# A change to a kernel

A Trainium2 kernel in raw Bass. Each change is traced through the code before it is run; then its result is given, and at the end why.

## The inputs

From the reference program:

~~~python
kernel_name = 'mk_decoder_postln_d1_seqx_r8_f940e2'
~~~

The reference program's inputs, by name, type and shape:

~~~text
x: float32 [16, 128, 256]
fside_S2_0: float32 [128]
ctx_2048: float32 [16, 128, 256]
L0_attn_wq: float32 [256, 256]
L0_attn_wk: float32 [256, 256]
L0_attn_wv: float32 [256, 256]
L0_attn_wo: float32 [256, 256]
L0_attn_fq1_w: float32 [16, 16]
L0_attn_fq1_b: float32 [16]
L0_attn_fq2_w: float32 [16, 16]
L0_attn_fq2_b: float32 [16]
L0_attn_fk1_w: float32 [16, 16]
L0_attn_fk1_b: float32 [16]
L0_attn_fk2_w: float32 [16, 16]
L0_attn_fk2_b: float32 [16]
L0_attn_norm_w: float32 [16]
L0_xattn_k: float32 [16, 256]
L0_ffn_gate_W_packed: int32 [2048, 128]
L0_ffn_gate_scales: float32 [2048, 8]
L0_ffn_up_W_packed: int32 [2048, 128]
L0_ffn_up_scales: float32 [2048, 8]
L0_ffn_down_W_packed: int32 [256, 1024]
L0_ffn_down_scales: float32 [256, 64]
~~~

## The kernel

This version passes the check below. Parts that the changes do not touch are left out, as marked.

~~~python
import concourse.bass as bass
from concourse import mybir
from contextlib import ExitStack
F32 = mybir.dt.float32
F32R = mybir.dt.float32r
I32 = mybir.dt.int32
F16 = mybir.dt.float16
ALU = mybir.AluOpType
ACT = mybir.ActivationFunctionType
AX = mybir.AxisListType
P = 128
B, S, D = 16, 128, 256
H, DK = 16, 16
NB = 4
G = B // NB
T = NB * S
KT = D // P
HT = 8
CH, CI = 16, 8
F = 2048
NT = F // P
# ... lines 22 to 24 left out
NU_S = KT * NB
# ... lines 26 to 28 left out
def count(eng, sem, per_group, g, k):
    value = per_group * g + k
    if isinstance(value, int) and value <= 0:
        return
    eng.wait_ge(sem, value)
def nothing(*_):
    pass
def decoder_layer(nc, x, xT, ctx, ctxT, wq, wk, wvT, woT, fT, bias, skip, toep,
# ... lines 37 to 40 left out
    xT_v = xT.rearrange("(k p) t -> p k t", p=P)
    ctxT_v = ctxT.rearrange("(k p) t -> p k t", p=P)
    with ExitStack() as stack:
        def sb(name, shape, dt=F32):
            return stack.enter_context(nc.sbuf_tensor(name, shape, dt))
        def sem(name):
            return stack.enter_context(nc.semaphore(name))
        fold_hi = sb("fold_hi", [P, 4, KT, D], F32R)
        fold_lo = sb("fold_lo", [P, 4, KT, D], F32R)
# ... lines 50 to 64 left out
        with ExitStack() as early:
            def sbe(name, shape, dt=F32):
                return early.enter_context(nc.sbuf_tensor(name, shape, dt))
            wv_sb = sbe("wv_sb", [P, KT, D])
            xT_sb = sbe("xT_sb", [P, KT, T])
# ... lines 70 to 73 left out
        xT_hi = sb("xT_hi", [P, KT, T], F32R)
        x_sb = sb("x_sb", [P, NB, D])
        ctxT_sb = sb("ctxT_sb", [P, KT, T])
        res_sb = ctxT_sb[:].rearrange("p k (b t) -> p (k b t)", b=NB).rearrange("p (b f) -> p b f", f=D)
        gate_q = sb("gate_q", [P, 2, T])
# ... lines 79 to 81 left out
        qT_sb = sb("qT_sb", [P, KT, T])
        rms_sb = x1T_sb = qT_sb
        kT_sb = sb("kT_sb", [P, KT, T])
# ... lines 85 to 93 left out
        x2_sb = sb("x2_sb", [P, NB, D])
        qbd = sb("qbd", [P, 4, T])
# ... lines 96 to 98 left out
        front_ps = stack.enter_context(nc.psum_tensor("front_bank", [P, 4, T], F32))
        psum = [None] * 4 + [stack.enter_context(nc.psum_tensor(f"bank{i}", [P, T], F32)) for i in range(4, 8)]
        fb = [front_ps[:, i, :] for i in range(4)]
        def o_part(mt):
            return front_ps[:, :, 256 + mt * S:256 + (mt + 1) * S]
        def factor_part(mt):
            return front_ps[:, :, mt * S:(mt + 1) * S]
        def by_seq(tile, mt):
# ... lines 107 to 112 stand in the diff
        ld_fold, ld_wo, ld_factors, ld_small, ld_xT, ld_x, ld_ctxT, ld_ctx, stored = sems(
            "ld_fold", "ld_wo", "ld_factors", "ld_small", "ld_xT", "ld_x", "ld_ctxT", "ld_ctx", "stored")
        ld_w = sems("ld_w_even", "ld_w_odd")
        ld_toep = sems(*[f"ld_toep{i}" for i in range(NTOEP)])
        fold_mm, proj_mm, v_mm, s_mm, o_mm, ms_mm, rT_mm, wo_mm, x1T_mm = sems(
            "fold_mm", "proj_mm", "v_mm", "s_mm", "o_mm", "ms_mm", "rT_mm", "wo_mm", "x1T_mm")
        y_mm, cT_mm, skip_mm, x2T_mm, gate_mm, up_mm, down_mm = sems(
            "y_mm", "cT_mm", "skip_mm", "x2T_mm", "gate_mm", "up_mm", "down_mm")
        foldhi_ready, foldlo_ready, wvhi_ready, wvlo_ready, xhi_ready, xlo_ready = sems(
            "foldhi_ready", "foldlo_ready", "wvhi_ready", "wvlo_ready", "xhi_ready", "xlo_ready")
        q2_ready, v_ready, sq_ready, wide_ready, rT_ready, x1T_ready = sems(
            "q2_ready", "v_ready", "sq_ready", "wide_ready", "rT_ready", "x1T_ready")
        x2hi_ready, gelu_ready, ihi_ready, whi_ready = sems(
            "x2hi_ready", "gelu_ready", "ihi_ready", "whi_ready")
        dve_const, bd_ready, qk_ready, sm_ready, on_ready, z_ready, conv_ready = sems(
            "dve_const", "bd_ready", "qk_ready", "sm_ready", "on_ready", "z_ready", "conv_ready")
        ms_ready, newton_step, rms_ready, half_ready, sk_ready, x2lo_ready, inter_ready, ilo_ready = sems(
            "ms_ready", "newton_step", "rms_ready", "half_ready", "sk_ready", "x2lo_ready", "inter_ready", "ilo_ready")
        shifted, masked, deq_ready, wlo_ready = sems("shifted", "masked", "deq_ready", "wlo_ready")
        y_ready, st_ready, mv_ready, ve_ready, ln_ready = (
            sems(*[f"{n}{i}" for i in (1, 2, 3)]) for n in ("y_ready", "st_ready", "mv_ready", "ve_ready", "ln_ready"))
# ... lines 134 to 144 left out
        x2T_hi = sb("x2T_hi", [P, 2, T], F32R)
# ... lines 146 to 168 left out
        slots[7] = [("factor", 0), pause, pause]
        slots[8] = [("outproj", 0), ("outproj", 1), pause]
        slots[9] = [("norm", 0), pause, ("x1T", 0)]
# ... lines 172 to 174 left out
        last_slots = [[] for _ in range(NT)]
# ... lines 176 to 181 left out
        last_slots[13], last_slots[14], last_slots[15] = join[0:3], join[3:6], [("norm2", 0)]
        def stages(g, s, third):
            now = (last_slots if g == G - 1 else slots)[s]
            cut = ((0, 0, 0, 0), (0, 1, 1, 1), (0, 1, 2, 2), (0, 1, 2, 3), (0, 1, 2, 4), (0, 1, 3, 5))[len(now)]
# ... lines 186 to 192 stand in the diff
        def is_last(g):
            return g == G - 1
# ... lines 195 to 201 stand in the diff
                for _ in range(times):
                    for n in pieces:
                        unpack(n)
                        break
            def run(g, stages):
                for name, k in stages:
                    if name in front:
                        front[name](g, k)
            def slot(prev, g, s, times=(0, 0, 0)):
                for i, part in enumerate((gate, up, down)):
                    beside(times[i])
                    part(prev, s)
                    if g is not None:
                        run(g, stages(g, s, i))
            beside(START)
            turn(None, None, 0, lambda pair: beside(1))
            for s in range(NT):
                for stage in slots[s]:
# ... lines 220 to 226 stand in the diff
                turn(g - 2, g - 1, g)
                for s in range(NT):
                    slot(g - 1, g, s)
            turn(G - 2, G - 1, None)
            for s in range(NT):
                slot(G - 1, None, s)
            finish()
        def spread_waits(eng, g, u):
            mt, b = u // NB, u % NB
            count(eng, qk_ready, 4, g, 2 * mt + 1)
            if u >= 4:
                count(eng, s_mm, NU_S, g, u - 3)
            elif u < 2:
                count(eng, y_mm, 16, g, 0)
                count(eng, conv_ready, 16, g, 0)
            return mt, b
# ... lines 243 to 266 stand in the diff
                sp.dma_start(raw_w[:, u % 2, :], codes[:, c * QC:(c + 1) * QC]).then_inc(ld_w[u % 2], 16)
                src = scales[:, c * QC:(c + 1) * QC].unsqueeze(1).broadcast_to([HT, P // HT, QC])
                sp.dma_start(raw_s[:, u % 2, :], src).then_inc(ld_w[u % 2], 16)
            fetch(0)
# ... lines 271 to 281 stand in the diff
                pair = slice(2 * j, 2 * j + 2)
                at = (G - 1) * NB + 2 * j
                sp.dma_start(out_v[:, at:at + 2, :], res_sb[:, pair]).then_inc(last_stored, 16)
            sp.wait_ge(stored, 16 * (G - 1))
            sp.wait_ge(last_stored, 32)
        @block.gpsimd
        def _(pool):
# ... lines 289 to 295 left out
            masks = ((head_one, HT, DK), (skip_mat, CH, CI))
# ... lines 297 to 313 left out
            def spread(g, u):
                mt, b = spread_waits(pool, g, u)
                nc.gpsimd.tensor_tensor(q_two[:, u % 4, 0:2],
                                        qT_sb[:, mt, b * S:(b + 1) * S].unsqueeze(1).broadcast_to([P, 2, S]),
                                        half_sel[:].unsqueeze(2).broadcast_to([P, 2, S]),
                                        ALU.mult).then_inc(spread_ready[1], 1)
            def score(g, u):
                if u + 2 < NU_S and u % 2:
                    spread(g, u + 2)
            def norm(g, _):
# ... lines 324 to 338 left out
            def products(g, h):
# ... lines 340 to 344 left out
                for kt in range(KT):
# ... lines 346 to 349 left out
                    nc.gpsimd.tensor_tensor(pairs(kv_sb, h % 2)[:, kt], v_i, c_j, ALU.mult).then_inc(kv_ready, 1)
            def turn(done, prev, g, beside=nothing):
                if prev is not None and not is_last(prev):
                    rstd(prev, 1)
                if g is not None:
                    for pair in range(4):
                        beside(pair)
                    spread(g, 1)
                if done is not None:
                    rstd(done, 2)
                    at = done * NB if isinstance(done, int) else pool.snap(done * NB)
                    count(pool, res_ready, NB, done, NB)
                    pool.dma_start(out_v[:, bass.ds(at, NB), :], res_sb).then_inc(stored, 16)
# ... lines 363 to 367 left out
        def _(act):
            def split_x(g):
                for kt in range(KT):
                    count(act, ld_xT, 16, g, 16)
                    nc.scalar.activation(xT_hi[:, kt, :], xT_sb[:, kt, :], ACT.Copy)\
                        .then_inc(xhi_ready, 1)
# ... lines 374 to 378 left out
            for i in range(4):
                if i == 2:
                    split_x(0)
                act.wait_ge(fold_mm, i + 1)
                nc.scalar.activation(fold_hi[:, i].rearrange("p k n -> p (k n)"), fb[i][:, :], ACT.Copy)\
                    .then_inc(foldhi_ready, 1)
            act.wait_ge(ld_wo, 32)
            nc.scalar.activation(wv_hi[:], wv_sb[:], ACT.Copy).then_inc(wvhi_ready, 1)
            act.wait_ge(filled, 6)
            act.wait_ge(bd_ready, 1)
            def unpack(step):
                n = step - 1
                if 0 <= n < NU:
                    m, c = units[n]
                    act.wait_ge(deq_ready, n + 1)
                    nc.scalar.activation(ffn_hi[:, m, :, c * QC:(c + 1) * QC], weight[:, n % 2], ACT.Copy)\
                        .then_inc(whi_ready, 1)
            def proj(g, p):
                is_q = p % 4 == 0
                count(act, proj_mm, 8, g, p + 1)
# ... lines 399 to 405 stand in the diff
                count(act, v_mm, 2, g, j + 1)
# ... lines 407 to 413 stand in the diff
                    last = nc.scalar.activation(q_two[:, u % 4, k], qT_sb[:, mt, b * S:(b + 1) * S],
                                                ACT.Copy, scale=half_sel[:, k:k + 1])
                last.then_inc(spread_ready[0], 1)
            def score(g, u):
# ... lines 418 to 423 stand in the diff
                nc.scalar.activation(by_seq(rms_sb, mt), o_part(mt), ACT.Square).then_inc(sq_ready, 1)
            def wide(g, _):
                count(act, ms_mm, 2, g, 2)
                count(act, rms_ready, 1, g, 1)
                nc.scalar.activation(rms_sb[:].rearrange("p k (n e) -> p (k n) e", e=DK),
                                     inv_rms[:].unsqueeze(2).broadcast_to([P, NB * H, DK]), ACT.Copy)\
                    .then_inc(wide_ready, 1)
            def factor(g, _):
                count(act, rT_mm, 2, g, 2)
                for mt in range(KT):
                    nc.scalar.activation(by_seq(fac_sb, mt), factor_part(mt), ACT.Copy).then_inc(rT_ready, 1)
            def x1T(g, _):
                for j in range(KT):
                    count(act, x1T_mm, 2, g, j + 1)
                    nc.scalar.activation(x1T_sb[:, j, :], fb[2 + j][:, :], ACT.Copy).then_inc(x1T_ready, 1)
# ... lines 439 to 443 left out
                act.dma_start(toep_sb[:, h % NTOEP, :], toep[h]).then_inc(ld_toep[h % NTOEP], 16)
            def conv(g, h):
                if h + NTOEP - 1 < CH:
                    load_filter(g, h + NTOEP - 1)
# ... lines 448 to 456 stand in the diff
                        beside(p // 2)
# ... lines 458 to 466 stand in the diff
                count(act, gate_mm, NT, g, n + 1)
                if n >= 2:
                    count(act, down_mm, NT, g, n - 1)
                nc.scalar.activation(inter[:, n % 2, :], gate_ps[:, :], ACT.Gelu_apprx_tanh).then_inc(gelu_ready, 1)
            def inner_hi(g, n):
                count(act, inter_ready, NT, g, n + 1)
                if n >= 2:
                    count(act, down_mm, NT, g, n - 1)
                nc.scalar.activation(inter_hi[:, n % 2, :], inter[:, n % 2, :], ACT.Copy).then_inc(ihi_ready, 1)
            schedule(act, turn, {"score": score, "squares": squares, "wide": wide, "factor": factor, "x1T": x1T,
                                 "norm": norm, "conv": conv},
                     gelu, inner_hi, nothing, unpack, nothing)
        @block.vector
        def _(dve):
            def split_x(g):
                for kt in range(KT):
                    count(dve, xhi_ready, 2, g, kt + 1)
                    nc.vector.tensor_tensor(xT_lo[:, kt, :], xT_sb[:, kt, :],
                                            xT_hi[:, kt, :].bitcast(F32), ALU.subtract).then_inc(xlo_ready, 1)
# ... lines 486 to 496 left out
            nc.vector.tensor_scalar(b_small[:, 5:6], b_small[:, 1:2], DK ** -0.5, None, ALU.mult).then_inc(bd_ready, 1)
            dve.wait_ge(ld_wo, 32)
            nc.vector.tensor_scalar(wo_sb[:], wo_sb[:], b_small[:, 4:5], None, ALU.mult).then_inc(dve_const, 1)
            for i in range(4):
# ... lines 501 to 503 left out
                nc.vector.tensor_tensor(fold_lo[:, i].rearrange("p k n -> p (k n)"), fb[i][:, :],
                                        fold_hi[:, i].rearrange("p k n -> p (k n)").bitcast(F32), ALU.subtract)\
                    .then_inc(foldlo_ready, 1)
# ... lines 507 to 534 left out
            def proj(g, p):
                mt, is_q = p // 4, p % 4 == 1
                count(dve, proj_mm, 8, g, p + 1)
                count(dve, q2_ready, 4, g, p // 2 + 1)
                if is_q:
# ... lines 540 to 546 stand in the diff
                if u == NU_S:
                    return
                count(dve, s_mm, NU_S, g, u + 1)
                count(dve, o_mm, NU_S, g, u)
                nc.vector.tensor_tensor(sc_sb.rearrange("p (r k) c -> p r k c", k=2),
# ... lines 552 to 557 stand in the diff
                    count(dve, wide_ready, 1, g, 0)
                nc.vector.tensor_scalar(mean_sq[:], fb[0][:, 0:NB * H], 1.0 / DK, RMS_EPS, ALU.mult, ALU.add)\
                    .then_inc(ms_ready, 1)
                count(dve, ms_ready, 1, g, 1)
# ... lines 562 to 575 left out
            def factor(g, _):
# ... lines 577 to 597 left out
            def normalise(g, ln, tile, into):
                for b in range(NB):
                    if b % 2 == 0:
                        count(dve, rstd_ready[ln], 2, g, b // 2 + 1)
                    nc.vector.tensor_scalar(into[:, b, :], tile[:, b, :], mv[:, ln, b, 0:1], ve[:, ln, b:b + 1],
                                            ALU.subtract, ALU.mult).then_inc(ln_ready[ln], 1)
            def outproj(g, j):
# ... lines 605 to 607 left out
                nc.vector.tensor_tensor(both, fb[j][:, :], both, ALU.add).then_inc(y_ready[0], 1)
                count(dve, y_ready[0], 2, g, j + 1)
                stats(g, 0, x_sb, j)
            def norm(g, _):
# ... lines 612 to 615 left out
            def conv_sum(g, h):
                count(dve, y_mm, 16, g, h + 1)
                count(dve, ld_ctxT, 16, g, 16)
                if h >= 2:
                    count(dve, conv_ready, 16, g, h - 1)
                for lt in range(KT):
                    c_i = channels(ctxT_sb, lt, h).unsqueeze(2).broadcast_to([P, NB, CI, CI])
                    last = nc.vector.tensor_tensor(pairs(z_sb, h % 2)[:, lt],
                                                   fb[h % 2][:, :].rearrange("p (k b j i) -> p k b j i", k=KT, b=NB, i=CI)[:, lt],
                                                   c_i, ALU.mult)
                last.then_inc(z_ready, 1)
                count(dve, z_ready, 16, g, h + 1)
                nc.vector.tensor_reduce(conv_sb[:, :, :, h * CI:(h + 1) * CI], pairs(z_sb, h % 2), AX.X, ALU.add)\
                    .then_inc(conv_ready, 1)
            def pair_of(tile, j):
                return tile[:, 2 * j:2 * j + 2].rearrange("p b f -> p (b f)")
            def gated_skip(g, j):
                count(dve, skip_mm, 2, g, j + 1)
                nc.vector.tensor_tensor(pair_of(ctx_sb, j), skip_bank(g, j)[:, :], pair_of(ctx_sb, j), ALU.mult)\
                    .then_inc(sk_ready, 1)
            def add_conv(g, j):
                count(dve, cT_mm, 2, g, j + 1)
                nc.vector.tensor_tensor(pair_of(x_sb, j), fb[2 + j][:, :], pair_of(x_sb, j), ALU.add)\
                    .then_inc(half_ready, 1)
            def add_skip(g, j):
                count(dve, half_ready, 2, g, j + 1)
                count(dve, sk_ready, 2, g, j + 1)
                nc.vector.tensor_tensor(pair_of(x_sb, j), pair_of(x_sb, j), pair_of(ctx_sb, j), ALU.add)\
                    .then_inc(y_ready[1], 1)
# ... lines 645 to 647 left out
            def x2_rest(g, j):
                add_skip(g, j)
                count(dve, y_ready[1], 2, g, j + 1)
                stats(g, 1, x_sb, j)
            def join(g, k):
# ... lines 653 to 657 left out
                elif k == 2:
                    add_conv(g, 0)
                    add_conv(g, 1)
                elif k == 3:
                    x2_rest(g, 0)
                elif k == 4:
                    add_skip(g, 1)
                else:
                    count(dve, y_ready[1], 2, g, 2)
                    stats(g, 1, x_sb, 1)
            def norm2(g, _):
                normalise(g, 1, x_sb, x2_of(g))
            def total(done):
                count(dve, down_mm, NT, done, NT)
                for j in range(2):
                    nc.vector.tensor_tensor(res_sb[:, 2 * j:2 * j + 2].rearrange("p b f -> p (b f)"), down_ps[j][:, :],
                                            x2_of(done)[:, 2 * j:2 * j + 2].rearrange("p b f -> p (b f)"), ALU.add)\
                        .then_inc(y_ready[2], 1)
            def turn(done, prev, g, beside=nothing):
# ... lines 677 to 682 stand in the diff
                    if not isinstance(g, int) or g:
                        split_x(g)
                if done is not None:
                    total(done)
                if prev is not None:
                    x2_half(prev, 0)
                    x2_rest(prev, 0)
                if g is not None:
                    proj(g, 1)
                    beside(0)
                if prev is not None:
                    x2_half(prev, 1)
                if g is not None:
                    proj(g, 3)
                    beside(1)
                if prev is not None:
                    x2_rest(prev, 1)
                if g is not None:
                    proj(g, 5)
                    beside(2)
                if prev is not None:
                    if done is not None:
                        count(dve, y_ready[2], 2, done, 2)
                    normalise(prev, 1, x_sb, x2_sb)
                if g is not None:
                    proj(g, 7)
                    beside(3)
                if done is not None:
                    count(dve, y_ready[2], 2, done, 2)
                    stats(done, 2, res_sb, 0)
                    stats(done, 2, res_sb, 1)
                if prev is not None:
                    split_x2(prev)
                if done is not None:
                    normalise(done, 2, res_sb, res_sb)
            def split_x2(g):
                for w in range(2):
# ... lines 720 to 725 stand in the diff
                count(dve, y_ready[2], 2, done, 2)
                stats(done, 2, res_sb, 0)
                stats(done, 2, res_sb, 1)
                normalise(done, 2, res_sb, res_sb)
            def split(g, n):
                count(dve, ihi_ready, NT, g, n + 1)
                if n >= 2:
                    count(dve, down_mm, NT, g, n - 1)
                nc.vector.tensor_tensor(inter_lo[:, n % 2, :], inter[:, n % 2, :], inter_hi[:, n % 2, :].bitcast(F32),
                                        ALU.subtract).then_inc(ilo_ready, 1)
            def inner(g, n):
                count(dve, up_mm, NT, g, n + 1)
                count(dve, gelu_ready, NT, g, n + 1)
                nc.vector.tensor_tensor(inter[:, n % 2, :], up_ps[:, :], inter[:, n % 2, :], ALU.mult).then_inc(inter_ready, 1)
            def finish():
                g = G - 1
                dve.wait_ge(stored, 16 * g)
                for j in range(2):
                    pair = slice(2 * j, 2 * j + 2)
                    dve.wait_ge(last_mm, j + 1)
                    nc.vector.tensor_tensor(res_sb[:, pair].rearrange("p b f -> p (b f)"), down_ps[j][:, :],
                                            x2_of(g)[:, pair].rearrange("p b f -> p (b f)"), ALU.add)\
                        .then_inc(y_ready[2], 1)
                    dve.wait_ge(y_ready[2], 2 * g + j + 1)
                    for b in (2 * j, 2 * j + 1):
                        nc.vector.bn_stats(st[:, 2, b, :], res_sb[:, b, :]).then_inc(st_ready[2], 1)
                for j in range(2):
                    pair = slice(2 * j, 2 * j + 2)
# ... lines 754 to 756 left out
                    dve.wait_ge(mv_ready[2], NB * g + 2 * j + 2)
                    nc.vector.tensor_scalar(ve[:, 2, pair], mv[:, 2, pair, 1], LN_EPS, None, ALU.add)\
                        .then_inc(ve_ready[2], 1)
                for b in range(NB):
# ... lines 761 to 767 stand in the diff
            pe.wait_ge(ld_fold, 32)
            for i in range(4):
                pe.wait_ge(dve_const, i + 1)
                raw = raw_wq if i < 2 else raw_wk
                for kt in range(KT):
                    for mt in range(KT):
                        at = kt * D + mt * P
                        last = nc.tensor.matmul(fb[i][:, at:at + P], raw[:, mt, kt * P:(kt + 1) * P], f_bd[:, i, :],
                                                start=True, stop=True)
                last.then_inc(fold_mm, 1)
            pe.wait_ge(ld_wo, 32)
            pe.wait_ge(dve_const, 8)
# ... lines 780 to 786 stand in the diff
                nc.tensor.matmul(ps, w_lo, x_hi, start=False, stop=False, skip_group_check=True)
# ... lines 788 to 818 stand in the diff
            def score(g, u):
                if u:
                    v = u - 1
                    mt, b = v // NB, v % NB
                    if v == 0:
                        count(pe, v_ready, 2, g, 2)
                    count(pe, sm_ready, NU_S, g, v + 1)
                    for odd in range(2):
                        for pair in range(4):
                            last = nc.tensor.matmul(
                                front_ps[32 * pair:32 * pair + 32, b, 256 + mt * S:256 + (mt + 1) * S],
                                v_sb[:, b, 4 * mt + pair, DK * odd:DK * odd + 2 * DK],
                                sc_sb[:, 2 * pair + odd, :], start=odd == 0, stop=odd == 1)
                    last.then_inc(o_mm, 1)
                if u < NU_S:
                    mt, b = u // NB, u % NB
                    if u == 0:
                        count(pe, qk_ready, 4, g, 4)
                        count(pe, v_ready, 2, g, 2)
                    count(pe, spread_ready[u % 2], NU_S // 2, g, u // 2 + 1)
                    for r in range(4):
                        rows = slice(32 * r, 32 * r + 32)
                        last = nc.tensor.matmul(front_ps[:, r, 0:2 * P].rearrange("p (k c) -> p k c", c=P),
                                                kT_sb[rows, mt, b * S:(b + 1) * S], q_two[rows, u % 4, 0:2],
                                                start=True, stop=True)
                    last.then_inc(s_mm, 1)
                keep_busy(g, 8 if u < NU_S else 4)
            def sums(g, mt):
                count(pe, sq_ready, 2, g, 2)
                for b in range(NB):
                    at = b * H + mt * HT
# ... lines 850 to 857 stand in the diff
                for mt in range(KT):
                    for b in range(NB):
# ... lines 860 to 866 stand in the diff
                    for kt in range(KT):
                        last = nc.tensor.matmul(fb[j][:, (b % 2) * D:(b % 2 + 1) * D],
# ... lines 869 to 876 stand in the diff
                    for j in range(KT):
                        last = nc.tensor.transpose(fb[2 + j][:, b * S:(b + 1) * S], x_sb[:, b, j * P:(j + 1) * P],
                                                   ident[:])
                        if b == NB - 1:
# ... lines 881 to 886 stand in the diff
                    count(pe, z_ready, 16, g, h - 1)
                n = NB * CI * CI
                diag, off = toep_sb[:, h % NTOEP, 0:P], toep_sb[:, h % NTOEP, P:2 * P]
                kv = kv_sb[:, h % 2, :]
                nc.tensor.matmul(fb[h % 2][:, 0:n], diag, kv[:, 0:n], start=True, stop=True)
                nc.tensor.matmul(fb[h % 2][:, n:2 * n], off, kv[:, 0:n], start=True, stop=False)
                count(pe, kv_ready, 32, g, 2 * h + 2)
                nc.tensor.matmul(fb[h % 2][:, n:2 * n], diag, kv[:, n:2 * n], start=False, stop=True).then_inc(y_mm, 1)
# ... lines 895 to 901 stand in the diff
            def conv_back(g):
                count(pe, conv_ready, 16, g, 16)
                for j in range(2):
                    for b in (2 * j, 2 * j + 1):
                        for lt in range(KT):
                            at = (b % 2) * D + lt * P
                            last = nc.tensor.transpose(fb[2 + j][:, at:at + P], conv_sb[:, lt, b, :], ident[:])
                    last.then_inc(cT_mm, 1)
            def join(g, k):
                if k == 0:
                    skips(g)
                elif k == 1:
                    conv_back(g)
            def x2T(g):
# ... lines 916 to 921 stand in the diff
                    count(pe, x2_ready, NB, g, b + 1)
                    for w in range(2):
                        last = nc.tensor.transpose(x2T_ps[w][:, b * S:(b + 1) * S], x2_of(g)[:, b, w::2], ident[:])
                        if b == NB - 1:
                            last.then_inc(x2T_mm, 1)
            def turn(done, prev, g, beside=nothing):
# ... lines 928 to 933 stand in the diff
                if prev is not None:
                    skips(prev)
                    conv_back(prev)
                if g is not None:
                    for p in range(8):
                        proj(g, p)
                    vproj(g, 0)
                if prev is not None:
                    x2T(prev)
                if g is not None:
                    vproj(g, 1)
            def weights_ready(g, n, m):
                if isinstance(g, int) and g == 0 and n % 2 == 0:
                    pe.wait_ge(wlo_ready, 3 * (n // 2) + m)
            def down(g, n, pair_done=None):
                weights_ready(g, n, 3)
                count(pe, ihi_ready, NT, g, n + 1)
                count(pe, ilo_ready, NT, g, n + 1)
                cols = slice(n // 2 * D, (n // 2 + 1) * D)
                for b in range(NB):
                    toks = slice(b * S, (b + 1) * S)
                    last = split_mm(down_ps[b // 2][:, (b % 2) * D:(b % 2 + 1) * D],
# ... lines 956 to 958 left out
                    if pair_done is not None and b % 2:
                        last.then_inc(pair_done, 1)
                if pair_done is None:
                    last.then_inc(down_mm, 1)
            def times_x2(g, n, m, ps, free, done):
# ... lines 964 to 966 left out
                cols = slice(n * P, (n + 1) * P)
                for w in range(2):
# ... lines 969 to 971 left out
                    last = split_mm(ps[:, :], ffn_hi[:, m, w, cols], ffn_lo[:, m, w, cols],
                                    x2T_hi[:, w, :], x2T_lo[:, w, :], w == 0, w == 1)
                last.then_inc(done, 1)
# ... lines 975 to 1028 left out
~~~

## The check

Each version is built for the chip and then run in the instruction-level simulator with its race detector on. The run must end, and the outputs must be finite and agree with the reference within bounds. A version can fail by a data race, a semaphore race, a deadlock, NaN or inf, wrong values, a read of memory that it has not written, or a refusal by the build. The simulator fills memory that was never written with NaN and refuses most reads of bytes that still belong to an earlier tile.

## Change 1, to the kernel above

~~~diff
--- before.py
+++ after.py
@@ -107,6 +107,7 @@
             return tile[:, mt, :].rearrange("p (b t) -> p b t", t=S)
         gate_ps, up_ps = psum[4], psum[5]
         down_ps = psum[6:8]
+        ffn_banks = psum[4:8]
         skip_ps = x2T_ps = psum[4:6]
         def sems(*names):
             return [sem(n) for n in names]
@@ -186,7 +187,7 @@
             return now[cut[third]:cut[third + 1]]
         def with_piece(name, k):
             return name in ("rms", "wide", "factor", "norm") or name == "score" and k < NU_S
-        SECOND = [(0, 1, 0) if 3 <= s <= 9 else (0, 0, 0) for s in range(NT)]
+        SECOND = [(0, 1, 0) if 1 <= s <= 9 else (0, 0, 0) for s in range(NT)]
         START = 1
         FIRST = START + 4 + sum(with_piece(*stage) for slot in slots for stage in slot)
         UNITS_FIRST = FIRST + 2
@@ -195,7 +196,15 @@
         def x2_of(g):
             return x_sb if is_last(g) else x2_sb
         def skip_bank(g, j):
-            return fb[j] if is_last(g) else skip_ps[j]
+            return fb[j] if is_last(g) or g == 0 else skip_ps[j]
+        def ahead(g):
+            return g == 1
+        def proj_bank(g, p):
+            if not ahead(g):
+                return fb[p % 2]
+            return ffn_banks[p] if p < 4 else fb[p - 4]
+        def v_bank(g, j):
+            return fb[j] if ahead(g) else fb[2 + j]
         def schedule(eng, turn, front, gate, up, down, unpack, finish):
             pieces = iter(range(NU + 2))
             def beside(times=1):
@@ -220,7 +229,7 @@
                     run(0, [stage])
                     if with_piece(*stage):
                         beside()
-            turn(None, 0, 1, lambda pair: beside(pair // 2))
+            turn(None, 0, 1)
             for s in range(NT):
                 slot(0, 1, s, SECOND[s])
             for g in range(2, G):
@@ -243,24 +252,22 @@
         block = stack.enter_context(nc.Block())
         @block.sync
         def _(sp):
-            def load_xT(g, tok):
+            def load_xT(g):
                 count(sp, v_mm, 2, g, 0)
-                sp.dma_start(xT_sb[:], xT_v[:, :, bass.ds(tok, T)]).then_inc(ld_xT, 16)
+                count(sp, proj_mm, 8, g, 0)
+                sp.dma_start(xT_sb[:], xT_v[:, :, bass.ds(g * T, T)]).then_inc(ld_xT, 16)
             def load(g):
-                tok, seq = (g * T, g * NB) if isinstance(g, int) else (sp.snap(g * T), sp.snap(g * NB))
-                if not isinstance(g, int) or g:
-                    load_xT(g, tok)
-                if isinstance(g, int):
-                    sp.wait_ge(*((z_ready, 16 * g) if g else (fold_mm, 4)))
-                else:
-                    count(sp, stored, 16, g, -16)
+                tok, seq = g * T, g * NB
+                if g > 1:
+                    load_xT(g)
+                sp.wait_ge(*((fold_mm, 4), (z_ready, 16), (stored, 16 * (g - 1)))[min(g, 2)])
                 sp.dma_start(ctxT_sb[:], ctxT_v[:, :, bass.ds(tok, T)]).then_inc(ld_ctxT, 16)
                 count(sp, x2_ready, NB, g, 0)
                 sp.dma_start(x_sb[:], x_v[:, bass.ds(seq, NB), :]).then_inc(ld_x, 16)
                 sp.dma_start(ctx_sb[:], ctx_v[:, bass.ds(seq, NB), :]).then_inc(ld_ctx, 16)
             sp.dma_start(raw_wq, wq.rearrange("(k p) n -> p k n", p=P)).then_inc(ld_fold, 16)
             sp.dma_start(raw_wk, wk.rearrange("(k p) n -> p k n", p=P)).then_inc(ld_fold, 16)
-            load_xT(0, 0)
+            load_xT(0)
             def fetch(u):
                 m, c = units[u]
                 codes, scales = packed[m]
@@ -271,11 +278,13 @@
             fetch(1)
             load(0)
             for u in range(2, len(units)):
+                if u == START + 4 + NU_S // 2:
+                    load_xT(1)
                 if u == UNITS_FIRST:
                     load(1)
                 sp.wait_ge(deq_ready, u - 1)
                 fetch(u)
-            with sp.Fori(2, G) as g:
+            for g in range(2, G):
                 load(g)
             for j in range(2):
                 sp.wait_ge(res_ready, NB * (G - 1) + 2 * j + 2)
@@ -399,7 +408,7 @@
                 count(act, qk_ready, 4, g, p // 2 - 1)
                 if p < 4:
                     count(act, cT_mm, 2, g, 0)
-                nc.scalar.activation(gate_q[:, (p // 2) % 2, :], fb[0][:, :], ACT.Identity,
+                nc.scalar.activation(gate_q[:, (p // 2) % 2, :], proj_bank(g, p)[:, :], ACT.Identity,
                                      scale=DK ** -0.5 if is_q else 1.0,
                                      bias=b_small[:, 5:6] if is_q else b_small[:, 3:4]).then_inc(q2_ready, 1)
             def vproj(g, j):
@@ -407,7 +416,7 @@
                 count(act, o_mm, NU_S, g, 0)
                 nc.scalar.activation(
                     v_sb[:, 2 * j:2 * j + 2].rearrange("p b t (w e) -> p (b t) w e", e=DK)[:, :, 0:3:2, :],
-                    fb[2 + j][:, :].rearrange("p (n w e) -> p n w e", w=2, e=DK), ACT.Copy).then_inc(v_ready, 1)
+                    v_bank(g, j)[:, :].rearrange("p (n w e) -> p n w e", w=2, e=DK), ACT.Copy).then_inc(v_ready, 1)
             def spread(g, u):
                 mt, b = spread_waits(act, g, u)
                 for k in range(2):
@@ -418,6 +427,10 @@
                 if u + 2 < NU_S and u % 2 == 0:
                     spread(g, u + 2)
             def squares(g, mt):
+                spread_done_and_square(g, mt)
+                if mt == KT - 1 and ahead(g + 1):
+                    split_x(g + 1)
+            def spread_done_and_square(g, mt):
                 count(act, o_mm, NU_S, g, NU_S)
                 count(act, spread_ready[0], NU_S // 2, g, 2 * mt + 2)
                 count(act, spread_ready[1], NU_S // 2, g, 2 * mt + 2)
@@ -448,9 +461,24 @@
             def norm(g, _):
                 for h in range(NTOEP - 1):
                     load_filter(g, h)
+                if ahead(g + 1):
+                    vproj(g + 1, 0)
+                    vproj(g + 1, 1)
+            def round_x2(g):
+                for w in range(2):
+                    count(act, x2T_mm, 2, g, w + 1)
+                    nc.scalar.activation(x2T_hi[:, w, :], x2T_ps[w][:, :], ACT.Copy).then_inc(x2hi_ready, 1)
             def turn(done, prev, g, beside=nothing):
+                if g is not None and ahead(g):
+                    proj(g, 0)
+                    proj(g, 2)
+                    round_x2(prev)
+                    proj(g, 4)
+                    proj(g, 6)
+                    spread(g, 0)
+                    return
                 if g is not None:
-                    if not isinstance(g, int) or g:
+                    if g:
                         split_x(g)
                     for p in range(0, 8, 2):
                         proj(g, p)
@@ -458,9 +486,7 @@
                     spread(g, 0)
                     vproj(g, 0)
                 if prev is not None:
-                    for w in range(2):
-                        count(act, x2T_mm, 2, prev, w + 1)
-                        nc.scalar.activation(x2T_hi[:, w, :], x2T_ps[w][:, :], ACT.Copy).then_inc(x2hi_ready, 1)
+                    round_x2(prev)
                 if g is not None:
                     vproj(g, 1)
             def gelu(g, n):
@@ -540,7 +566,7 @@
                     count(dve, on_ready, 2, g, 0)
                 else:
                     count(dve, skip_mm, 2, g, 0)
-                nc.vector.scalar_tensor_tensor((qT_sb if is_q else kT_sb)[:, mt, :], fb[1][:, :],
+                nc.vector.scalar_tensor_tensor((qT_sb if is_q else kT_sb)[:, mt, :], proj_bank(g, p)[:, :],
                                                b_small[:, 0:1] if is_q else b_small[:, 2:3],
                                                gate_q[:, (p // 2) % 2, :], ALU.add, ALU.mult).then_inc(qk_ready, 1)
             def score(g, u):
@@ -552,6 +578,9 @@
                                         front_ps[:, :, 0:2 * P].rearrange("p r (k c) -> p r k c", c=P),
                                         causal[:].unsqueeze(1).unsqueeze(1).broadcast_to([P, 4, 2, P]), ALU.mult)\
                     .then_inc(sm_ready, 1)
+            def squares(g, mt):
+                if mt == KT - 1 and ahead(g + 1):
+                    split_x(g + 1)
             def rms(g, _):
                 count(dve, ms_mm, 2, g, 2)
                 if not isinstance(g, int) or g:
@@ -677,6 +706,9 @@
                 if prev is not None and is_last(prev):
                     last_turn(done, prev)
                     return
+                if g is not None and ahead(g):
+                    second_turn(prev, g)
+                    return
                 if prev is not None:
                     conv_sum(prev, CH - 1)
                 if g is not None:
@@ -720,6 +752,20 @@
                     count(dve, x2hi_ready, 2, g, w + 1)
                     nc.vector.tensor_tensor(x2T_lo[:, w, :], x2T_ps[w][:, :], x2T_hi[:, w, :].bitcast(F32),
                                             ALU.subtract).then_inc(x2lo_ready, 1)
+            def second_turn(prev, g):
+                conv_sum(prev, CH - 1)
+                gated_skip(prev, 0)
+                gated_skip(prev, 1)
+                add_conv(prev, 0)
+                x2_rest(prev, 0)
+                add_conv(prev, 1)
+                x2_rest(prev, 1)
+                proj(g, 1)
+                normalise(prev, 1, x_sb, x2_sb)
+                proj(g, 3)
+                split_x2(prev)
+                proj(g, 5)
+                proj(g, 7)
             def last_turn(done, prev):
                 split_x2(prev)
                 total(done)
@@ -761,7 +807,7 @@
                     dve.wait_ge(rstd_ready[2], 2 * g + b // 2 + 1)
                     nc.vector.tensor_scalar(res_sb[:, b, :], res_sb[:, b, :], mv[:, 2, b, 0:1], ve[:, 2, b:b + 1],
                                             ALU.subtract, ALU.mult).then_inc(res_ready, 1)
-            schedule(dve, turn, {"score": score, "rms": rms, "factor": factor, "outproj": outproj, "norm": norm,
+            schedule(dve, turn, {"score": score, "squares": squares, "rms": rms, "factor": factor, "outproj": outproj, "norm": norm,
                                  "conv": conv, "join": join, "norm2": norm2}, nothing, inner, split, unpack, finish)
         @block.tensor
         def _(pe):
@@ -780,7 +826,8 @@
             def keep_busy(g, times):
                 if isinstance(g, int) and g == 0:
                     for _ in range(times):
-                        nc.tensor.matmul(down_ps[1][:, :], fold_hi[:, 0, 0, 0:P], xT_hi[:, 0, :],
+                        nc.tensor.matmul(down_ps[1][:, :], fold_hi[:, 0, 0, 0:P],
+                                         fold_hi[:, 0].rearrange("p k n -> p (k n)"),
                                          start=True, stop=True, skip_group_check=True)
             def split_mm(ps, w_hi, w_lo, x_hi, x_lo, start, stop):
                 nc.tensor.matmul(ps, w_hi, x_lo, start=start, stop=False, skip_group_check=True)
@@ -788,31 +835,40 @@
                 return nc.tensor.matmul(ps, w_hi, x_hi, start=False, stop=stop, skip_group_check=True)
             def proj(g, p):
                 mt, is_k, first = p // 4, p % 4 // 2, p % 2
-                if p == 0:
-                    count(pe, z_ready, 16, g, 0)
-                if isinstance(g, int) and g == 0:
-                    pe.wait_ge(foldlo_ready, 2 if p < 2 else 4)
-                if first:
-                    count(pe, qk_ready, 4, g, p // 2)
+                if ahead(g):
+                    if p in (4, 5):
+                        pe.wait_ge(sk_ready, 2 * (g - 1) + p - 3)
+                    elif p > 5:
+                        pe.wait_ge(half_ready, 2 * (g - 1) + p - 5)
                 else:
-                    count(pe, q2_ready, 4, g, p // 2)
+                    if p == 0:
+                        count(pe, sk_ready, 2, g, 0)
+                        count(pe, z_ready, 16, g, 0)
+                    if g == 0:
+                        pe.wait_ge(foldlo_ready, 2 if p < 2 else 4)
+                    if first:
+                        count(pe, qk_ready, 4, g, p // 2)
+                    else:
+                        count(pe, q2_ready, 4, g, p // 2)
                 i = 2 * is_k + (0 if first else 1)
                 cols = slice(mt * P, (mt + 1) * P)
                 for kt in range(KT):
                     if p == 0:
                         count(pe, xlo_ready, 2, g, kt + 1)
-                    last = split_mm(fb[first][:, :], fold_hi[:, i, kt, cols], fold_lo[:, i, kt, cols],
+                    last = split_mm(proj_bank(g, p)[:, :], fold_hi[:, i, kt, cols], fold_lo[:, i, kt, cols],
                                     xT_hi[:, kt, :], xT_lo[:, kt, :], kt == 0, kt == KT - 1)
                 last.then_inc(proj_mm, 1)
             def vproj(g, j):
-                if j == 0:
+                if ahead(g):
+                    pe.wait_ge(y_ready[0], 2 * (g - 1) + j + 1)
+                elif j == 0:
                     count(pe, half_ready, 2, g, 0)
                     if isinstance(g, int) and g == 0:
                         pe.wait_ge(wvlo_ready, 1)
                 for b in (2 * j, 2 * j + 1):
                     for kt in range(KT):
                         toks = slice(b * S, (b + 1) * S)
-                        last = split_mm(fb[2 + j][:, (b % 2) * D:(b % 2 + 1) * D], xT_hi[:, kt, toks],
+                        last = split_mm(v_bank(g, j)[:, (b % 2) * D:(b % 2 + 1) * D], xT_hi[:, kt, toks],
                                         xT_lo[:, kt, toks], wv_hi[:, kt, :], wv_lo[:, kt, :],
                                         kt == 0, kt == KT - 1)
                 last.then_inc(v_mm, 1)
@@ -850,8 +906,9 @@
                     last = nc.tensor.matmul(fb[0][:, at:at + HT], rms_sb[:, mt, b * S:(b + 1) * S], head_sel[:],
                                             start=True, stop=True)
                 last.then_inc(ms_mm, 1)
-                if mt == KT - 1:
-                    keep_busy(g, 15)
+                if mt == KT - 1 and ahead(g + 1):
+                    for p in range(3):
+                        proj(g + 1, p)
             def factor(g, _):
                 count(pe, wide_ready, 1, g, 1)
                 wide = rms_sb[:].rearrange("p k t -> p (k t)")
@@ -860,7 +917,9 @@
                         at = b * D + mt * P
                         last = nc.tensor.transpose(front_ps[:, b, mt * S:(mt + 1) * S], wide[:, at:at + P], ident[:])
                     last.then_inc(rT_mm, 1)
-                keep_busy(g, 8)
+                if ahead(g + 1):
+                    proj(g + 1, 3)
+                keep_busy(g, 3)
             def outproj(g, j):
                 count(pe, on_ready, 2, g, 2)
                 for b in (2 * j, 2 * j + 1):
@@ -869,8 +928,9 @@
                                                 o_sb[:, kt, b * S:(b + 1) * S], wo_sb[:, kt, :],
                                                 start=kt == 0, stop=kt == KT - 1)
                 last.then_inc(wo_mm, 1)
-                if j:
-                    keep_busy(g, 10)
+                if j and ahead(g + 1):
+                    vproj(g + 1, 0)
+                    vproj(g + 1, 1)
             def x1T(g, _):
                 for b in range(NB):
                     count(pe, x1_ready, NB, g, b + 1)
@@ -881,6 +941,8 @@
                             last.then_inc(x1T_mm, 1)
                 keep_busy(g, 4)
             def conv(g, h):
+                if ahead(g + 1) and h < 2:
+                    pe.wait_ge(v_ready, 2 * g + h + 3)
                 count(pe, ld_toep[h % NTOEP], 16 * CH // NTOEP, g, 16 * (h // NTOEP + 1))
                 count(pe, kv_ready, 32, g, 2 * h + 1)
                 if h >= 2:
@@ -895,7 +957,7 @@
             def skips(g):
                 for j in range(2):
                     count(pe, prod_ready, 2, g, j + 1)
-                    if is_last(g):
+                    if is_last(g) or ahead(g + 1):
                         pe.wait_ge(z_ready, 16 * g + CH - 1 + j)
                     nc.tensor.matmul(skip_bank(g, j)[:, :], skip_mat[:].rearrange("p h i -> p (h i)"), prod_sb[:, j, :],
                                      start=True, stop=True).then_inc(skip_mm, 1)
@@ -916,6 +978,9 @@
                 if is_last(g):
                     pe.wait_ge(gelu_ready, NT * g)
                     pe.wait_ge(inter_ready, NT * g)
+                elif g == 0:
+                    pe.wait_ge(q2_ready, 5)
+                    pe.wait_ge(qk_ready, 5)
                 else:
                     count(pe, sk_ready, 2, g, 2)
                 for b in range(NB):
@@ -928,6 +993,13 @@
                 if prev is not None and is_last(prev):
                     x2T(prev)
                     down(done, NT - 1)
+                    return
+                if g is not None and ahead(g):
+                    skips(prev)
+                    conv_back(prev)
+                    for p in range(4, 8):
+                        proj(g, p)
+                    x2T(prev)
                     return
                 if done is not None:
                     down(done, NT - 1)
~~~

### Trace

1. Hunks in order.
- `ffn_banks = psum[4:8]` names PSUM banks 4 to 7.
- `SECOND` gives one weight piece in slots 1 to 9 instead of 3 to 9. `turn(None, 0, 1)` drops its `beside`.
- `skip_bank(0, j)` becomes `fb[j]`. `ahead(g)` is true for g == 1 only. `proj_bank(1, p)` is bank 4+p for p < 4 and `fb[p-4]` otherwise. `v_bank(1, j)` is `fb[j]`.
- SP: `load_xT` gains a `proj_mm` wait, `load_xT(1)` moves to u == 9, and `Fori` becomes a Python loop.
- ACT and DVE: banks go through the new functions, `split_x(1)` moves into `squares(0, 1)`, ACT `vproj(1, *)` moves into `norm(0)`, and each engine gets its own turn for g = 1.
- PE: `keep_busy` reads `fold_hi` instead of `xT_hi`. `proj(1, 0..2)` goes into the sums stage, `proj(1, 3)` into `factor(0)` followed by `keep_busy(g, 3)`, and `vproj(1, *)` into `outproj(0, 1)`. `conv`, `skips`, `x2T` and `turn` get new waits.

2. Weight pieces. The removed lambda gave 0+0+1+1 = 2 pieces; slots 1 and 2 now give 2. If the 12 front pieces are 8 scores, rms, wide, factor and norm, FIRST = 1+4+12 = 17. Pieces 0 to 16 then leave `wlo_ready` at 15, and n = 8 needs at most 3*4+3 = 15. n = 10 needs 18, by which time slots 1 to 9 have given nine more. SP stops for `load(1)` at u = 19 with units up to 18 fetched, and the turn now consumes none. No hang arises here.

3. Does loading xT(1) early overwrite live data? `load_xT(1)` waits `v_mm` 2 and `proj_mm` 8. The eighth projection follows `xlo_ready` 2, so ACT and DVE have both read `xT_sb` by then. `load_xT(1)` comes after the u = 8 wait on `deq_ready` 7, which the turn and first scores provide. `split_x(1)` waits `ld_xT` 32, then writes `xT_hi`; its PE readers ended with `v_mm` 2, and `keep_busy` no longer reads it. The new `keep_busy` operand, `fold_hi[:, 0]` flattened, is [P, 512] of F32R, written by ACT before the projections, whose `foldlo_ready` wait follows `foldhi_ready`. The allocation lines around `early` are partly left out, so an overlay of `xT_sb` cannot be judged.

4. PE `proj(1, 0)` waits `xlo_ready` 3 and 4, which DVE `squares` raises after ACT's `xhi_ready` 3 and 4. ACT reaches these after its second square, and PE's sums wait only `sq_ready` 2. The order is acyclic.

5. Value projection. `vproj(1, j)` writes `fb[j]` after `y_ready[0]` reaches j+1, that is after DVE's `tensor_tensor(both, fb[j]...)`. ACT drains in `norm(0)` and raises `v_ready` to 3 and 4. `conv(0, 0)` and `conv(0, 1)` wait exactly `2 * g + h + 3` = 3 and 4 before writing `fb[0]` and `fb[1]`. The overwrite of `v_sb` is guarded by `o_mm` 8. This region is sound.

6. Who else writes banks 4 to 7 between the early projections and their readers? `proj(1, 3)` has `last.then_inc(proj_mm, 1)` on `proj_bank(1, 3)` = `ffn_banks[3]` = `psum[7]`. `down_ps = psum[6:8]`, so `down_ps[1]` is also `psum[7]`. `keep_busy` executes `nc.tensor.matmul(down_ps[1][:, :], ... start=True, stop=True, ...)` over all 512 columns.
In `factor(0)` the PE order is `proj(g + 1, 3)`, then `keep_busy(g, 3)` with g = 0: three full overwrites of bank 7. Later `x1T(0)` ends with `keep_busy(g, 4)`: four more.

7. Could the reader come before the overwrite? DVE reads `proj_bank(1, 3)` in `second_turn`, after `conv_sum(prev, CH - 1)`. That call waits `y_mm` 16, incremented by the last convolution on PE. `x1T` stands in `slots[9]`, and `factor` in slot 7. The chain into the convolution's later products is on the same PE queue; matmuls complete in program order according to the Trainium skill's TensorE page. If every x1T precedes the last convolution, which the pipeline needs for x1, the read is ordered behind all seven overwrites. Even the three in `factor` alone suffice, since outproj, x1T and conv follow them.
So no race is reported here. Does accumulation save the old value? No: the start matmul overwrites its output elements, as the PSUM page says of `first_mm`. Nothing recomputes `proj(1, 3)`.

8. Effect. For p = 3, `is_q` is false and mt = 0, so `scalar_tensor_tensor(kT_sb[:, 0, :], bank7, b_small[:, 2:3], gate_q...)` multiplies the gate by a product of folded query weights with themselves. Half of group 1's keys are finite but wrong: one of their two factors is unrelated to the tokens. Scores for 8 of 16 heads in four sequences are wrong, and the RMS normalisation of the heads keeps that error from being small by scale.

9. Remaining turn. `skips(0)` waits `z_ready` 15 and 16 before `fb[0]`, `fb[1]`. `proj(1, 4)` and `(1, 5)` wait `sk_ready` 1 and 2; `(1, 6)` and `(1, 7)` wait `half_ready` 1 and 2, after `add_conv` has read `fb[2]`, `fb[3]`. `x2T(0)` waits `q2_ready` 5 and `qk_ready` 5, so banks 4 and 5 are drained.
ACT: proj 0 and 2, `round_x2`, 4, 6. DVE: 1, normalise, 3, `split_x2`, 5, 7. ACT proj 2 needs no second key product; its wait is `qk_ready` 4. `round_x2` needs `x2T`, which needs normalise and `qk_ready` 5, both available. ACT proj 6 waits `qk_ready` 6, given by DVE proj 3. No cycle appears. `down(0, 0)` enters banks 6 and 7 only after `ihi_ready` and `ilo_ready`, issued behind both drains.

10. Group 2: `load_xT(2)` waits `v_mm` 4 and `proj_mm` 16, both reached; `stored` 16*(2-1) = 16 equals the old value. `skip_bank(1, j)` is `skip_ps` with `x2T(1)` waiting `sk_ready` 4. Nothing fails there.

11. Weighing: the overwrite of bank 7 is certain on every schedule, ordered by one PE queue and by semaphores toward DVE, and its data are finite. No earlier hang, race or refusal was found in the printed lines. The forecast is that the run ends and group 1's outputs differ from the reference.

Verdict before the run: it gives wrong values (chance of passing: 4 in 100).

### Result

The version deadlocked.

~~~text
DeadlockException: Deadlock detected!
simulate(): machine quiescent with 7 timeline(s) still parked — deadlock:
  Core 0: PE waits for DVE, DVE waits for PE.
  Core 0: PE is stuck at I-4394 (EventSemaphore, just before kernel.py:833): sk_ready (Sem158) is 3 and must be >= 4. DVE I-2168 (TensorTensor, kernel.py:663) would add 1, but comes 2 instructions after I-2165, where DVE is stuck; 4 more instructions would add to it.
  Core 0: DVE is stuck at I-2165 (EventSemaphore, just before kernel.py:569): proj_mm (Sem116) is 16 and must be >= 18. PE I-4402 (Matmult, kernel.py:835) would add 1, but comes 7 instructions after I-4394, where PE is stuck; 15 more instructions would add to it.
  Core 0: ACT is stuck at I-847 (EventSemaphore, just before kernel.py:411): proj_mm (Sem116) is 16 and must be >= 17. PE I-4402 (Matmult, kernel.py:835) would add 1, but comes 7 instructions after I-4394, where PE is stuck; 15 more instructions would add to it.
  Core 0: SP is stuck at I-141 (DMACopy, kernel.py:264): stored (Sem108) is 0 and must be >= 16. PL I-341 (DMACopy, kernel.py:371) would add 16, but comes 6 instructions after I-329, where PL is stuck; 2 more instructions would add to it.
  Core 0: PL is stuck at I-329 (TensorTensor, kernel.py:321): ve_ready2 (Sem176) is 2 and must be >= 3. DVE I-2186 (TensorScalarPtr, kernel.py:622) would add 1, but comes 14 instructions after I-2165, where DVE is stuck; 5 more instructions would add to it.
~~~

## Trying a fix

PE waits in proj(2, 0), on the added count(pe, sk_ready, 2, g, 0), for sk_ready 4; it is 3. DVE waits in proj(2, 1) for proj_mm 18; it is 16, and PE has yet to issue that group's projections. In DVE's turn x2_half(prev, 1), which likely holds gated_skip(1, 1), follows proj(g, 1), so each waits for the other. ACT, Pool and SP wait behind them. The added wait protects nothing: it is skipped for g = 1, counts 0 for g = 0, and from g = 2 skip_bank(g - 1, j) is skip_ps, while z_ready already guards fb[0] and fb[1]. Removing it beats reordering DVE. Step 6 found a second fault, in bank 7: proj(1, 3) has to follow both keep_busy calls, so it moves to the end of x1T(0).

~~~diff
--- before.py
+++ after.py
@@ -843,5 +843,4 @@
                 else:
                     if p == 0:
-                        count(pe, sk_ready, 2, g, 0)
                         count(pe, z_ready, 16, g, 0)
                     if g == 0:
@@ -918,6 +917,4 @@
                         last = nc.tensor.transpose(front_ps[:, b, mt * S:(mt + 1) * S], wide[:, at:at + P], ident[:])
                     last.then_inc(rT_mm, 1)
-                if ahead(g + 1):
-                    proj(g + 1, 3)
                 keep_busy(g, 3)
             def outproj(g, j):
@@ -941,4 +938,6 @@
                             last.then_inc(x1T_mm, 1)
                 keep_busy(g, 4)
+                if ahead(g + 1):
+                    proj(g + 1, 3)
             def conv(g, h):
                 if ahead(g + 1) and h < 2:
~~~

PE can issue proj(2, 0) after z_ready 32, so DVE gets proj_mm 18 and goes on to its second gated skip. The moved proj(1, 3) is still the fourth projection of its group, so every proj_mm count holds, and no printed keep_busy follows it on bank 7. xT_hi and xT_lo stay intact, since load_xT(2) waits for proj_mm 16. The risk is a race or a wrong value in groups 2 and 3 that the deadlock hid, or something in the left-out lines. Chance of passing: 85 in 100.

The patched version passed the check.

The run confirms that the deadlock is gone and that the outputs agree; the patched version was not run on a chip. The patch cures both faults. No run tested the bank 7 hunks alone. "`proj(1, 3)` has to follow both `keep_busy` calls" is too strong: dropping the calls that follow it would also do. The patch gives up issuing `proj(1, 3)` in `factor`. The body of `x2_half` is left out, so the name `gated_skip(1, 1)` was inferred; the message itself puts the missing `sk_ready` increment two instructions after DVE's stuck wait.

## Why change 1 failed

An engine's stream is in order, so a wait holds back every later increment of that engine; the code and the message give this rule. Before the change, `proj` at p = 0 waited on `z_ready` for the last convolution's reads, and on `q2_ready` for the gate's. The Trainium skill's page on debugging hangs names unsatisfiable waits as a cause of hangs, so a chip would hang too.

The trace in hindsight. Step 10 closed group 2 with "Nothing fails there" after checking loads and `skip_bank(1, j)`. It never evaluated the added `count(pe, sk_ready, 2, g, 0)`, and step 1 did not list it. Step 1 is also wrong that PE's `turn` gets new waits: its hunk adds a branch and no wait of its own. The general branch was treated as if it had kept its old waits. The forecast of step 11, that the run ends, is false for that reason.

The fault of steps 6 to 8 stands by the code, but no run showed its wrong values, since the deadlock ended the simulation before the comparison. The patched version does not have it: `proj(g + 1, 3)` now comes after the `keep_busy` calls of both `factor` and `x1T`.

To carry over. When a wait is added to a stage, compute its value for every group that reaches it; here it is 0 for group 0 and first binds in group 2. Then find whether the increment it needs comes behind a wait, on one engine or through a chain of engines, for something that the waiting engine issues only after the new wait.
